# A change to a kernel

A Trainium2 kernel in raw Bass. Each change is traced through the code before it is run; then its result is given, and at the end why.

## The inputs

From the reference program:

~~~python
kernel_name = 'mk_cond_seq_d2_seqx_r4_4bc551'
~~~

The reference program's inputs, by name, type and shape:

~~~text
x: float32 [2, 1024, 288]
cond_1152: float32 [2, 288]
L0_cond_W_qkv: float32 [288, 864]
L0_cond_b_qkv: float32 [864]
L0_cond_W_proj: float32 [288, 288]
L0_cond_b_proj: float32 [288]
L0_cond_W_fc1: float32 [288, 1152]
L0_cond_b_fc1: float32 [1152]
L0_cond_W_fc2: float32 [1152, 288]
L0_cond_b_fc2: float32 [288]
L0_cond_W_ada: float32 [288, 1728]
L0_cond_b_ada: float32 [1728]
L1_cond_qkv_w: float32 [288, 864]
L1_cond_qkv_b: float32 [864]
L1_cond_proj_w: float32 [288, 288]
L1_cond_proj_b: float32 [288]
L1_cond_fc1_w: float32 [288, 1152]
L1_cond_fc1_b: float32 [1152]
L1_cond_fc2_w: float32 [1152, 288]
L1_cond_fc2_b: float32 [288]
L1_cond_ada_w: float32 [288, 1728]
L1_cond_ada_b: float32 [1728]
~~~

## The kernel

This version passes the check below. Parts that the changes do not touch are left out, as marked.

~~~python
from contextlib import ExitStack
import concourse.bass as bass
from concourse import mybir
F32 = mybir.dt.float32
F16 = mybir.dt.float16
BF16 = mybir.dt.bfloat16
ALU = mybir.AluOpType
ACT = mybir.ActivationFunctionType
AX = mybir.AxisListType
P = 128
B, L, C = 2, 1024, 288
H, D = 16, 18
FF = 4 * C
NT = B * L // P
TB = L // P
KB = 2
R = C - KB * P
EPS = 1e-6
HS, WS = 16.0, 64.0
UN = 1.0 / (HS * WS)
HG = 4
NG = B * H // HG
# ... lines 23 to 31 left out
def hidden_blocks_kernel(nc, x, cond, qkv_w, qkv_b, proj_w, proj_b, fc1_w, fc1_b, fc2_w, fc2_b,
                         ada_w, ada_b, identity, ones_rows, lo_rows, max_rows, zeros, out):
    gelus = [ACT.Gelu_apprx_tanh, ACT.Gelu]
    with ExitStack() as ctx:
# ... lines 36 to 138 left out
        w_high, w_masked = sem("w_high"), sem("w_masked")
# ... lines 140 to 154 left out
        max_mm, max_done, neg_done, split_done = (sem("max_mm"), sem("max_done"), sem("neg_done"),
                                                  sem("split_done"))
        parts_ready, max_turned, max_row = sem("parts_ready"), sem("max_turned"), sem("max_row")
        scores_ready, probs_ready, pv_done = sem("scores_ready"), sem("probs_ready"), sem("pv_done")
        o_copied, o_turned, recip_done, o_ready = (sem("o_copied"), sem("o_turned"), sem("recip_done"),
                                                   sem("o_ready"))
        proj_mm, proj_y, x_mid = sem("proj_mm"), sem("proj_y"), sem("x_mid")
        fc1_mm, g_ready, g_hi, g_split = sem("fc1_mm"), sem("g_ready"), sem("g_hi"), sem("g_split")
        fc2_mm, fc2_y, fc2_g, x_new = sem("fc2_mm"), sem("fc2_y"), sem("fc2_g"), sem("x_new")
        out_done = sem("out_done")
        N_CONST = 8
        CONSTS = 16 * 4
        FULL, MIXED = 1, 6
        def weight_jobs(l):
            jobs = []
            for w, b, dst, n, done in ((qkv_w[l], qkv_b[l], w_qkv, NW_QKV, (qkv_mm, NT * l)),
                                       (proj_w[l], proj_b[l], w_proj, C, (proj_mm, NT * l)),
                                       (fc1_w[l], fc1_b[l], w_fc1, NW_FC1, (fc1_mm, 4 * FT * l))):
                for k in range(KB):
                    jobs.append(([(slice(0, P), w[k * P:(k + 1) * P, :])], n, dst[:, k, :], dst[:, KB + k, :], done))
                src = [(slice(R * i, R * i + R), w[KB * P:C, :]) for i in range(3)]
                src += [(slice(3 * R + i, 3 * R + i + 1), b.rearrange("(a n) -> a n", a=1)) for i in range(2)]
                src += [(slice(3 * R + 2, P), zeros[0:R - 2, 0:n])]
                jobs.append((src, n, dst[:, 4, :], None, done))
            fc2_v = fc2_w[l].rearrange("(f p) n -> p f n", p=P)
            for f0, f1 in ((0, 4), (4, 8), (8, 9)):
                n = (f1 - f0) * C
                jobs.append(([(slice(0, P), fc2_v[:, f0:f1, :])], n,
                             w_fc2[:, 0, f0:f1, :].rearrange("p f n -> p (f n)"),
                             w_fc2[:, 1, f0:f1, :].rearrange("p f n -> p (f n)"), (fc2_mm, NT * l)))
            return jobs
# ... lines 186 to 198 stand in the diff
        def raw(l, i):
            if (l, i) in ACT_JOBS[1:QKV_JOBS]:
                return stacks[:].rearrange("p a m h n -> p (a m h n)").bitcast(F32)[:, NW_QKV * (i - 1):NW_QKV * i]
            return w_raw[:, 0:JOBS[l][i][1]]
        def loaded(l, i):
            if (l, i) in ACT_JOBS[0:QKV_JOBS]:
                return w_first[i], 16 * len(JOBS[l][i][0])
            jobs = (JOBS[0] + JOBS[1])[QKV_JOBS:NJ * l + i + 1]
            return w_in, 16 * sum(len(job[0]) for job in jobs)
        def scaled(l, i):
            return sum(2 + (JOBS[a][b][3] is None) for a, b in ACT_JOBS[0:ACT_JOBS.index((l, i)) + 1])
        SLOTS = 2 * KT
        FIRST_SIDE, END_SIDE, M_SLOT = 1, SLOTS - 2, SLOTS - 2
        side = []
        for j in range(HG):
            for i in range(2 * TB):
                if i in (4, 8) and j + 1 < HG:
                    side.append(("T", i // 4 - 1, j + 1))
                side.append(("S", j, i // 2, i % 2))
        cut = [len(side) * n // (END_SIDE - FIRST_SIDE) for n in range(END_SIDE - FIRST_SIDE + 1)]
        def slot_side(n):
            if n == 0:
                return [("T", 0, 0), ("T", 1, 0)], [], []
            if n == M_SLOT:
                return [], [], [("M",)]
            if n > M_SLOT:
                return [], [], []
            steps = side[cut[n - FIRST_SIDE]:cut[n - FIRST_SIDE + 1]]
            between, after = (len(steps) + 1) // 3, len(steps) // 3
            before = len(steps) - between - after
            return steps[:before], steps[before:before + between], steps[before + between:]
# ... lines 230 to 244 left out
        def attended(l, t):
            if l and (not isinstance(t, int) or t >= TB):
# ... lines 247 to 249 left out
        @block.sync
        def _(sp):
            def load_ada(l):
                if l:
                    sp.wait_ge(part_step, 2 * PSTEPS * NG * l)
                sp.dma_start(ada_w_sb, ada_w[l].rearrange("(k p) n -> p k n", p=96)).then_inc(ada_in, 16)
                sp.dma_start(ada_b_sb, ada_b[l].rearrange("(a n) -> a n", a=1).to_broadcast([P, 6 * C])
                             ).then_inc(ada_in, 16)
            with nc.allow_non_contiguous_dma(reason="576 numbers"):
                for b in range(B):
                    sp.dma_start(cond_t[:].rearrange("p (k b) -> p k b", b=B)[:, :, b],
                                 cond[b].rearrange("(k p) -> p k", p=96)).then_inc(cond_in, 16)
            sp.dma_start(ident[:], identity).then_inc(const_in, 16)
            sp.dma_start(ones_raw[:], ones_rows).then_inc(const_in, 16)
            sp.dma_start(max_raw[:], max_rows).then_inc(const_in, 16)
            sp.dma_start(lo_row[:], lo_rows).then_inc(const_in, 16)
            load_ada(0)
            x_v = x.rearrange("b (t p) n -> p (b t) n", p=P)
            for q in range(4):
                sp.dma_start(x_sb[:, 4 * q:4 * q + 4, :], x_v[:, 4 * q:4 * q + 4, :]).then_inc(x_in, 16)
            def load_weights(l, lo, hi):
                for i in range(lo, hi):
                    if NJ * l + i >= QKV_JOBS:
                        sp.wait_ge(w_ready, NJ * l + i)
                    for rows, src in JOBS[l][i][0]:
                        dst = raw(l, i)[rows, :]
                        if len(src.shape) == 3:
                            dst = dst.rearrange("p (f n) -> p f n", n=C)
                        sp.dma_start(dst, src).then_inc(loaded(l, i)[0], 16)
            load_weights(0, 0, 1)
            sp.dma_start(fc2_bias[:], fc2_b[0].rearrange("(a n) -> a n", a=1).to_broadcast([P, C])
                         ).then_inc(fc2_bias_in, 16)
# ... lines 282 to 292 stand in the diff
                    sp.dma_start(turned_out[b, :, t * P:(t + 1) * P, :].rearrange("h p d -> p h d"),
                                 v_sb[:, TB * b + t, :, 0:D]).then_inc(o_stored, 16)
                    if b:
                        sp.wait_ge(o_stored, 16 * (TB * b + t + 1))
                        rows = turned_out[b].rearrange("(T e) (a r) d -> e a T (r d)", e=2, r=H)
                        for e in range(2):
                            p0, n = P // 2 * e + P // H * t, P // H
                            sp.dma_start(qk_sb[p0:p0 + n, 0:TB, 0:C], rows[e, n * t:n * (t + 1)]
                                         ).then_inc(o_loaded_1, 16)
                if b == 0:
                    sp.wait_ge(o_stored, 16 * TB)
                    rows = turned_out[b].rearrange("h (a r) d -> (h a) (r d)", r=H).rearrange(
                        "(t p) (h d) -> p t h d", p=P, h=H)
                    for t in range(TB):
                        sp.dma_start(v_sb[:, t, :, 0:D], rows[:, t]).then_inc(o_loaded, 16)
            o_v = out.rearrange("b (t p) n -> p (b t) n", p=P)
            for c in range(4):
                sp.wait_ge(x_new, NT + 4 * c + 4)
                sp.dma_start(o_v[:, 4 * c:4 * c + 4, :], x_sb[:, 4 * c:4 * c + 4, :]).then_inc(out_done, 16)
            sp.wait_ge(out_done, 64)
        @block.gpsimd
        def _(pool):
            steps = [0]
            def chain(ins):
                steps[0] += 1
                ins.then_inc(w_step, 1)
# ... lines 319 to 328 stand in the diff
                        chain(nc.gpsimd.tensor_scalar(w_mask[:, 0:n], dst_hi, lo_row[:, 0:1], None, ALU.mult))
                        last = nc.gpsimd.tensor_tensor(dst_hi, w_raw[:, 0:n], w_mask[:, 0:n], ALU.subtract)
                    else:
                        last = nc.gpsimd.tensor_tensor(dst_lo, w_raw[:, 0:n], dst_hi, ALU.subtract)
                    last.then_inc(w_ready, 1)
            def finish_weights(l, i):
                _, n, dst_hi, dst_lo, _ = JOBS[l][i]
                pool.wait_ge(w_scaled, scaled(l, i))
                if dst_lo is None:
                    last = nc.gpsimd.tensor_tensor(dst_hi, raw(l, i), w_mask[:, 0:n], ALU.subtract)
                else:
                    last = nc.gpsimd.tensor_tensor(dst_lo, raw(l, i), dst_hi, ALU.subtract)
                last.then_inc(w_ready, 1)
            def head_step(s, u):
                if not isinstance(s, int) or 0 <= s - 6 < NT:
                    t = s - 6
                    pool.wait_ge(ev_mult, t + 1)
                    for i in range(2):
                        low = ev_low[:, H // 4 * C * i:H // 4 * C * (i + 1)]
                        nc.gpsimd.tensor_tensor(low, low, ev_high[i], ALU.add).then_inc(ev_paired, 1)
                t = s - 3
                if not isinstance(s, int) or 0 <= t < NT:
                    pool.wait_ge(qk_ready, NT + t + 1)
                    if not isinstance(s, int) or t > 1:
                        pool.wait_ge(qk_summed, t - 1)
                if not isinstance(s, int) or 2 <= s < NT:
                    pool.wait_ge(hi_ready[0], NT + s + 1)
                    nc.gpsimd.tensor_tensor(hs[u][:, 1, :], hn[u], hs[u][:, 0, :], ALU.subtract
                                            ).then_inc(lo_ready[0], 1)
                if not isinstance(s, int) or 0 <= t < NT:
                    multiply_slices(nc.gpsimd, t, qk_single[1 - u], D - POOLED, D, SINGLES - POOLED)
                    if not isinstance(s, int) or t > 0:
# ... lines 361 to 369 left out
            def cut_parts(src, m, order, n):
                st = stage[:, m].rearrange("p t h s -> p (t h) s")
                src4 = src.rearrange("p t (h d) -> p t h d", d=D)
# ... lines 373 to 376 left out
                first = [order.index(i) for i in (1, 2, 3)]
# ... lines 378 to 389 left out
                last = nc.gpsimd.tensor_tensor(at(first[2]), rs, at(first[1]), ALU.subtract)
                for part in range(PARTS):
# ... lines 392 to 395 left out
                    for lo, hi in pieces:
                        zeros_in = zero_col[:].unsqueeze(1).to_broadcast([P, TB * HG, hi - lo])
                        last = nc.gpsimd.tensor_tensor(at(part, lo, hi), at(f, lo, hi), zeros_in, ALU.add)
                last.then_inc(part_step, 1)
            def add_projection(l, t):
# ... lines 401 to 403 left out
                if l and isinstance(t, int) and t > 1:
# ... lines 405 to 415 left out
                    cut_parts(qk_sb[:, TB * u:TB * (u + 1), cols], m, order, 2 * n + m)
                if first_round:
                    pool.wait_ge(v_ready, NT * l + TB * (u + 1))
                else:
                    pool.wait_ge(pv_done, SLOTS * (n - 1))
                nc.gpsimd.tensor_tensor(v_group[:, u, :, :, 0:D + 1],
                                        v_sb[:, TB * u:TB * (u + 1), bass.ds(p * HG, HG), :],
                                        zero_col[:].unsqueeze(1).unsqueeze(1).to_broadcast([P, TB, HG, D + 1]),
                                        ALU.add).then_inc(vg_ready, 1)
            chain(nc.gpsimd.memset(power[:], -0.5))
            chain(nc.gpsimd.memset(zero_col[:], 0.0))
            pool.wait_ge(const_in, CONSTS)
            pool.wait_ge(stat_ready, NT)
            nc.gpsimd.tensor_tensor(rstd[:].unsqueeze(2), mean_var[:, :, 1:2],
                                    power[:].unsqueeze(1).to_broadcast([P, NT, 1]), ALU.pow).then_inc(rstd_ready, NT)
            for i in range(QKV_JOBS):
                finish_weights(0, i)
            for l in range(2):
                if l == 0:
                    for u in range(2):
                        group_parts(l, 0, u, True)
                    with pool.Fori(1, HG) as p:
                        for u in range(2):
                            group_parts(l, p, u, False)
                    split_weights(0, QKV_JOBS, FC1_JOBS)
                else:
                    for s in range(NT + LAG + 1):
                        if s == FIRST:
                            with pool.Fori(FIRST // 2, LAST // 2) as i:
                                for u in range(2):
                                    head_step(2 * i + u, u)
# ... lines 447 to 454 stand in the diff
                stats = 2 * NT * l + NT
                first = 2
                if l == 0:
                    add_projection(0, 0)
                    add_projection(0, 1)
                else:
                    first = TB - 3
                with pool.Fori(first, NT) as t:
                    add_projection(l, t)
                    invert(t - 2, stats + t - 2)
                for t in (NT - 2, NT - 1):
                    invert(t, stats + t)
                def add_mlp(t):
                    n = NT * l + t
                    pool.wait_ge(fc2_y, n + 1)
                    nc.gpsimd.tensor_tensor(y_sb[:, t % 2, :], y_sb[:, t % 2, :], ada[:, t // TB, 5, :],
                                            ALU.mult).then_inc(fc2_g, 1)
                    pool.wait_ge(fc2_g, n + 1)
                    nc.gpsimd.tensor_tensor(x_sb[:, t, :], x_sb[:, t, :], y_sb[:, t % 2, :],
                                            ALU.add).then_inc(x_new, 1)
                add_mlp(0)
                with pool.Fori(1, NT) as t:
                    add_mlp(t)
                    if l == 0:
                        invert(t - 1, stats + NT + t - 1)
                if l == 0:
                    invert(NT - 1, stats + 2 * NT - 1)
        @block.vector
        def _(dve):
            dve.wait_ge(const_in, CONSTS)
            nc.vector.tensor_copy(ident16[:], ident[:])
# ... lines 486 to 525 left out
            def scale_ada(l):
                src = ada_next if l else ada
                dve.wait_ge(ada_sum, 4 * B * (l + 1))
                nc.vector.tensor_scalar(ada[:, :, 0:4:3, :], src[:, :, 0:4:3, :], HS, None, ALU.mult)
                last = nc.vector.tensor_scalar(ada[:, :, 1:5:3, :], src[:, :, 1:5:3, :], 1.0, HS,
                                               ALU.add, ALU.mult)
                if l:
                    last = nc.vector.tensor_copy(ada[:, :, 2, :], src[:, :, 2, :])
                last.then_inc(ada_ready, 1)
# ... lines 535 to 556 left out
                dve.wait_ge(split_done, 3 * g + 3)
                nc.vector.tensor_tensor(at[:, :, :, 2], rest, at[:, :, :, 1], ALU.subtract
                                        ).then_inc(parts_ready, 1)
            def place_maxima(g, par, bk):
                dve.wait_ge(max_turned, g + 1)
                for j in range(HG):
                    nc.vector.tensor_copy(stacks[MR:MR + MROWS, par, 1, j, :],
                                          bank16(bk, BF16)[MR:MR + MROWS, :]).then_inc(max_row, 1)
            def normalise_o(g, p, u, c, bk):
                o = bank(bk).rearrange("p (k d) -> p k d", d=VW)
                dve.wait_ge(o_turned, QC * g + c + 1)
                nc.vector.reciprocal(o_recip[:, c].unsqueeze(2), o[:, :, D:D + 1]).then_inc(recip_done, 1)
                dve.wait_ge(recip_done, QC * g + c + 1)
                t0, n = TB * u + TB // QC * c, TB // QC
                nc.vector.tensor_tensor(
                    v_sb[:, t0:t0 + n, bass.ds(p * HG, HG), 0:D],
                    o[:, :, 0:D].rearrange("p (t h) d -> p t h d", h=HG),
                    o_recip[:, c].rearrange("p (t h) -> p t h", h=HG).unsqueeze(3).to_broadcast([P, n, HG, D]),
                    ALU.mult).then_inc(o_ready, 1)
            def side_slot(g, par, n, bk, done):
                for step in steps_of(n):
                    if step[0] == "T" and step[1:] in BY_DVE:
                        _, m, j = step
                        dve.wait_ge(stack_turned, NT_STEPS * g + TURNS.index((m, j)) + 1)
                        nc.vector.tensor_copy(stacks[0:SK, par, m, j, :], bank16(side_bank(bk), BF16)[0:SK, :]
                                              ).then_inc(stack_by_dve, 1)
                    elif step[0] == "S":
                        reduce_scores(g, done, side_bank(bk))
                        done += 1
                        if done == NS_STEPS:
                            split_maxima(g)
                    elif step[0] == "M":
# ... lines 589 to 605 stand in the diff
            def attention_half(l, p, u, bk, with_side, first):
# ... lines 607 to 614 stand in the diff
                    if n == O_SLOTS[1] and not first:
                        normalise_o(g - 1, p if u else p - 1, 1 - u, 1, side_bank(bk))
                        bk += 1
                    if with_side:
                        bk, done = side_slot(g + 1, 1 - u, n, bk, done)
                return bk
            def attention():
                bk, done = 0, 0
                for n in range(SLOTS):
                    bk, done = side_slot(0, 0, n, bk, done)
                bk = attention_half(0, 0, 0, bk, True, True)
                attention_half(0, 0, 1, bk, True, False)
                with dve.Fori(1, HG - 1) as p:
                    bk = attention_half(0, p, 0, 0, True, False)
                    attention_half(0, p, 1, bk, True, False)
                bk = attention_half(0, HG - 1, 0, 0, True, False)
                bk = attention_half(0, HG - 1, 1, bk, False, False)
                normalise_o(NG - 1, HG - 1, 1, 1, side_bank(bk))
            def take_projection(l, t, u, peeled):
                n = NT * l + t
                dve.wait_ge(proj_mm, n + 1)
                if not peeled:
                    dve.wait_ge(x_mid, n - 1)
                nc.vector.scalar_tensor_tensor(y_sb[:, u, :], bank(2 + u)[:, 0:C], UN, ada[:, t // TB, 2, :],
                                               ALU.mult, ALU.mult).then_inc(proj_y, 1)
            def proj_low(l, t, u):
                dve.wait_ge(hi_ready[1], NT * l + t + 1)
                nc.vector.scalar_tensor_tensor(hs[u][:, 1, :].rearrange("p (h d) -> p h d", d=D),
                                               attended(l, t), HS,
                                               hs[u][:, 0, :].rearrange("p (h d) -> p h d", d=D),
                                               ALU.mult, ALU.subtract).then_inc(lo_ready[1], 1)
            def proj_step(l, s, u):
                def inside(lag):
                    return not isinstance(s, int) or 0 <= s - lag < NT
# ... lines 649 to 656 left out
                if inside(3):
                    take_projection(l, s - 3, 1 - u, isinstance(s, int) and s - 3 < 2)
                elif inside(5):
                    nc.vector.memset(carrier[:], 0.0)
                if inside(5):
                    nc.vector.bn_aggr(mv[:, 0, :], bn[:, 0, :]).then_inc(stat_agg, 1)
                    dve.wait_ge(stat_agg, n + 1)
                    nc.vector.tensor_tensor(mean_var[:, s - 5, :], mv[:, 0, :], eps_pair[:], ALU.add
                                            ).then_inc(stat_ready, 1)
            def mlp_normalise(l, t, i):
                normalise(2, t, i % 2, NT * l + t, 2 * NT * l + NT + t, t // TB, 3)
            def mlp_chunk(l, c, last):
                for f in range(FT):
                    n = FT * (4 * l + c) + f
                    if not last and f % 2 == 0:
                        i = f // 2
                        if i:
                            low_part(2, i - 1, NT * l + 4 * (c + 1) + i - 1)
                        if i < 4:
                            mlp_normalise(l, 4 * (c + 1) + i, i)
                    dve.wait_ge(g_hi, n + 1)
                    nc.vector.scalar_tensor_tensor(gs[:, f, 1, :], g_sb[f % 2], HS, gs[:, f, 0, :],
                                                   ALU.mult, ALU.subtract).then_inc(g_split, 1)
                if last and l == 0:
                    scale_ada(1)
                    for t in range(2):
                        normalise(0, t, t, NT + t, 2 * NT + t, 0, 0)
                    for t in range(2):
                        low_part(0, t, NT + t)
                for i in range(4 + 2):
                    if i < 4:
                        n = NT * l + 4 * c + i
                        dve.wait_ge(fc2_mm, n + 1)
                        if i > 1 or l or not isinstance(c, int) or c:
# ... lines 691 to 699 stand in the diff
                        statistics(t, 2 * NT * (l + 1) + t)
            def multiply_qk(t, u):
                if not isinstance(t, int) or t:
                    dve.wait_ge(qk_paired, t)
                dve.wait_ge(qk_ready, NT + t + 1)
                multiply_slices(nc.vector, t, qk_prod, 0, 2 * PAIRS)
                if not isinstance(t, int) or t > 1:
                    dve.wait_ge(qk_summed, t - 1)
                multiply_slices(nc.vector, t, qk_single[u], 2 * PAIRS, D - POOLED).then_inc(qk_mult, 1)
            def subtract_maxima(t):
                sums = bank(6)[:, 0:H * H].rearrange("p (h k) -> p h k", h=H)
                dve.wait_ge(qk_summed, t + 1)
                nc.vector.tensor_reduce(head_max, sums, AX.X, ALU.max).then_inc(head_top, 1)
                if not isinstance(t, int) or t:
                    dve.wait_ge(head_exp, t)
                dve.wait_ge(head_top, t + 1)
                nc.vector.tensor_tensor(head_s, sums, head_max.unsqueeze(2).to_broadcast([P, H, H]),
                                        ALU.subtract).then_inc(head_sub, 1)
            def weigh_v(t, u):
                e = head_e[u].rearrange("p h k -> p k h")
                dve.wait_ge(v_ready, NT + t + 1)
                dve.wait_ge(head_exp, t + 1)
                nc.vector.tensor_reduce(head_sum[u], head_e[u], AX.X, ALU.add).then_inc(head_total, 1)
                def part(dst, k0, k1):
                    n = k1 - k0
                    return nc.vector.tensor_tensor(
                        dst.rearrange("p (k h d) -> p k h d", k=n, h=H),
                        e[:, k0:k1].unsqueeze(3).to_broadcast([P, n, H, D]),
                        v_sb[:, t, k0:k1, 0:D].unsqueeze(2).to_broadcast([P, n, H, D]), ALU.mult)
                if not isinstance(t, int) or t:
                    dve.wait_ge(ev_paired, 2 * t)
                part(ev_high[0], H // 2, 3 * H // 4)
# ... lines 732 to 734 left out
                if not isinstance(t, int) or t:
# ... lines 736 to 743 left out
            def head_step(s, u):
                def inside(lag):
                    return not isinstance(s, int) or 0 <= s - lag < NT
                if inside(0) and (not isinstance(s, int) or s > 1):
# ... lines 748 to 759 left out
                                      ).then_inc(cond_ready, 1)
            dve.wait_ge(silu_ready, 1)
            spread_cond()
            dve.wait_ge(x_in, 16 * 4)
            for t in range(NT):
                nc.vector.bn_stats(bn_first[:, t, :], x_sb[:, t, :]).then_inc(stat_raw, 1)
            dve.wait_ge(stat_raw, NT)
            for t in range(NT):
                nc.vector.bn_aggr(mean_var[:, t, :], bn_first[:, t, :]).then_inc(stat_agg, 1)
            dve.wait_ge(stat_agg, NT)
            nc.vector.tensor_scalar(mean_var[:, :, 1:2], mean_var[:, :, 1:2], EPS, None, ALU.add
                                    ).then_inc(stat_ready, NT)
            add_ada_bias(0)
            scale_ada(0)
            for l in range(2):
                if l == 0:
                    for t in range(2):
                        qkv_tile(l, t, t)
                    with dve.Fori(1, TB) as i:
                        for u in range(2):
                            qkv_tile(l, 2 * i + u, u)
                    attention()
                    dve.wait_ge(part_step, 2 * PSTEPS * NG)
                    spread_cond()
                else:
                    dve.wait_ge(x_new, NT)
                    nc.vector.tensor_copy(ada[:, :, 5, :], ada_next[:, :, 5, :]).then_inc(gate_moved, 1)
                    dve.wait_ge(gate_moved, 1)
                    for s in range(FIRST):
                        head_step(s, s % 2)
                    with dve.Fori(FIRST // 2, LAST // 2) as i:
                        for u in range(2):
# ... lines 792 to 797 stand in the diff
                            proj_step(1, n, n % 2)
                    dve.wait_ge(o_loaded_1, 32 * TB)
                if l == 0:
                    for t in range(6):
                        proj_step(l, t, t % 2)
                with dve.Fori(TB // 2 if l else 3, TB - 2) as i:
                    for u in range(2):
                        proj_step(l, 2 * i + u, u)
                for t in range(NT - 4, NT + 5):
                    proj_step(l, t, t % 2)
                    i = t - (NT - 4)
                    if 1 < i < 6:
                        low_part(2, i - 2, NT * l + i - 2)
                    if i < 4:
                        mlp_normalise(l, i, i)
                dve.wait_ge(fc2_bias_in, 16 * (l + 1))
# ... lines 814 to 820 stand in the diff
        @block.scalar
        def _(act):
            act.wait_ge(cond_in, 16 * B)
# ... lines 824 to 837 stand in the diff
                    chain(nc.scalar.activation(w_mask[:, 0:n], dst_hi, ACT.Copy, scale=lo_row[:, 0:1]))
            def head_step(s, u):
                def inside(lag):
                    return not isinstance(s, int) or 0 <= s - lag < NT
                if isinstance(s, int) and s < 2:
                    if s == 0:
                        high_part(0, 0, NT, 2)
                        high_part(0, 1, NT + 1, 2)
                elif inside(0):
                    high_part(0, u, NT + s, 2)
                if inside(2):
                    take_qkv(1, s - 2, u)
                if inside(0):
                    take_hT(0, u, NT + s, hT[u])
                if inside(4):
                    t = s - 4
                    if not isinstance(s, int) or t > 1:
                        act.wait_ge(ev_mult, t - 1)
                    act.wait_ge(head_sub, t + 1)
                    nc.scalar.activation(head_e[u].rearrange("p h k -> p (h k)"),
                                         head_s.rearrange("p h k -> p (h k)"), ACT.Exp).then_inc(head_exp, 1)
            act.wait_ge(const_in, CONSTS)
            for i in range(QKV_JOBS):
                scale_weights(0, i)
            def high_part(ph, i, n, gap):
                act.wait_ge(h_ready[ph], n + 1)
                if gap:
                    act.wait_ge(turned[ph], n + 1 - gap)
                nc.scalar.activation(parts_of(ph, i)[:, 0, :], hn[i % 2], ACT.Copy).then_inc(hi_ready[ph], 1)
            def take_hT(ph, u, n, dst):
                act.wait_ge(turned[ph], n + 1)
                nc.scalar.activation(dst, bank16(u, F16)[:, 0:5 * P].rearrange("p (k n) -> p k n", k=5),
                                     ACT.Copy).then_inc(hT_ready[ph], 1)
            def take_qkv(l, t, u):
                act.wait_ge(qkv_mm, NT * l + t + 1)
                if l and isinstance(t, int) and t == 0:
# ... lines 874 to 917 left out
            def attention_half(l, p, u, bk, with_side, first):
                g, k = NG * l + 2 * p + u, 0
                for n in range(SLOTS):
                    exponents(g, n, first and n < 2, first, isinstance(g, int) and g == 1)
# ... lines 922 to 938 left out
            def proj_step(l, s, u):
                if not isinstance(s, int) or s < NT:
                    if not isinstance(s, int) or l or s > 1:
# ... lines 942 to 944 left out
                if not isinstance(s, int) or s:
                    take_hT(1, 1 - u, NT * l + s - 1, hT[1 - u])
            def mlp_chunk(l, c, last):
                t1 = 4 * (c + 1)
                for f in range(FT):
                    n = FT * (4 * l + c) + f
                    act.wait_ge(fc1_mm, n + 1)
                    if l or not isinstance(c, int) or c or f > 1:
                        act.wait_ge(g_split, n if f == 0 else n - 1)
                    nc.scalar.activation(g_sb[f % 2], bank(2 + f % 2), gelus[l], scale=UN).then_inc(g_ready, 1)
                    if f == 0 and (l or not isinstance(c, int) or c):
                        act.wait_ge(fc2_mm, NT * l + 4 * c)
                    act.wait_ge(g_ready, n + 1)
                    nc.scalar.activation(gs[:, f, 0, :], g_sb[f % 2], ACT.Copy, scale=HS).then_inc(g_hi, 1)
                    if not last and f % 2 == 1:
                        high_part(2, f // 2, NT * l + t1 + f // 2, 4)
                if not last:
                    for i in range(4):
                        take_hT(2, MLP_BANKS[i], NT * l + t1 + i, h2T[:, :, P * i:P * (i + 1)])
            for l in range(2):
                if l == 0:
                    for t in range(2):
                        qkv_tile(l, t, t, True)
                    with act.Fori(1, TB) as i:
                        for u in range(2):
                            qkv_tile(l, 2 * i + u, u, False)
                    for u in range(2):
                        take_qkv(l, NT - 2 + u, u)
                    attention()
                    act.wait_ge(o_ready, QC * NG)
                else:
                    for s in range(NT + LAG + 1):
                        if s == FIRST:
                            with act.Fori(FIRST // 2, LAST // 2) as i:
                                for u in range(2):
                                    head_step(2 * i + u, u)
# ... lines 981 to 988 stand in the diff
                            proj_step(1, n, n % 2)
                    act.wait_ge(o_loaded_1, 32 * TB)
                if l == 0:
                    for t in range(2):
                        proj_step(l, t, t)
                with act.Fori(TB // 2 if l else 1, TB - 2) as i:
                    for u in range(2):
                        proj_step(l, 2 * i + u, u)
                for i in range(6):
                    if i < 5:
                        proj_step(l, NT - 4 + i, i % 2)
                    if 0 < i < 5:
                        high_part(2, i - 1, NT * l + i - 1, 4 if l else 0)
                    if i > 1:
                        take_hT(2, FIRST_BANKS[i - 2], NT * l + i - 2, h2T[:, :, P * (i - 2):P * (i - 1)])
                mlp_chunk(l, 0, False)
                with act.Fori(1, 3) as c:
                    mlp_chunk(l, c, False)
                mlp_chunk(l, 3, True)
        @block.tensor
        def _(pe):
            def turn(ph, u, n, first, parts=None, banks=2):
                pe.wait_ge(lo_ready[ph], n + 1)
                if not first:
                    pe.wait_ge(hT_ready[ph], n + 1 - banks)
                at = bank16(u, F16)
                both = parts or hs[u]
                for s in range(2):
                    for k in range(KB):
                        blk = KB * s + k
                        nc.tensor.transpose(at[:, blk * P:(blk + 1) * P], both[:, s, k * P:(k + 1) * P], ident16[:])
# ... lines 1020 to 1035 left out
            def head_step(s, u):
                def inside(lag):
                    return not isinstance(s, int) or 0 <= s - lag < NT
                if inside(2):
                    qkv_mms(1, s - 2, u, isinstance(s, int) and s - 2 < 2)
                if inside(6):
                    t = s - 6
                    if not isinstance(s, int) or t:
# ... lines 1044 to 1050 left out
                if inside(0):
                    turn(0, u, NT + s, isinstance(s, int) and s < 2)
                if inside(3):
                    t = s - 3
                    if not isinstance(s, int) or t:
# ... lines 1056 to 1063 left out
            def stack_taken(g, m, j):
                mine = [turn for turn in TURNS if (turn in BY_DVE) == ((m, j) in BY_DVE)]
                return (stack_by_dve if (m, j) in BY_DVE else stack_by_act), len(mine) * g + mine.index((m, j)) + 1
            def side_step(g, par, step, count, bk, freed):
                sem_freed, value = freed
                pe.wait_ge(sem_freed, value)
                if step[0] == "T":
                    _, m, j = step
                    k = count["T"]
# ... lines 1073 to 1078 left out
                    count["T"] += 1
                    return stack_taken(g, m, j)
                if step[0] == "S":
                    _, j, t, half = step
                    k = count["S"]
# ... lines 1084 to 1090 left out
                    count["S"] += 1
# ... lines 1092 to 1129 left out
            def attention_half(l, p, u, bk, recent, with_side, last, first):
                g, count = NG * l + 2 * p + u, {"T": 0, "S": 0}
                def side(steps, bk):
                    for step in steps:
                        freed = side_step(g + 1, 1 - u, step, count, side_bank(bk), recent.pop(0))
# ... lines 1135 to 1137 left out
                for n in range(SLOTS):
# ... lines 1139 to 1152 left out
                    else:
                        if not last:
                            scores(g + 1, 1 - u, 0, 0, False)
                        weigh(g, u, n, first)
                        if not last:
                            scores(g + 1, 1 - u, 0, 1, False)
                return bk
            def attention():
                bk, count = 0, {"T": 0, "S": 0}
                recent = [(hT_ready[0], NT - 1), (hT_ready[0], NT), (ada_sum, 4 * B)]
                for n in range(SLOTS):
                    for step in steps_of(n):
                        recent.append(side_step(0, 0, step, count, side_bank(bk), recent.pop(0)))
# ... lines 1166 to 1191 left out
            def proj_step(l, s, u):
                if not isinstance(s, int) or s > 1:
                    proj_mms(l, s - 2, u, isinstance(s, int) and s < 4)
                turn(1, u, NT * l + s, isinstance(s, int) and s < 2)
            def mlp_chunk(l, c, last):
                pe.wait_ge(hT_ready[2], NT * l + 4 * (c + 1))
                for f in range(FT):
                    n = FT * (4 * l + c) + f
                    if l or not isinstance(c, int) or c or f > 1:
# ... lines 1201 to 1205 left out
                if not last:
# ... lines 1207 to 1209 left out
                for i in range(4):
                    n = NT * l + 4 * c + i
                    if l or not isinstance(c, int) or c or i > 1:
# ... lines 1213 to 1235 left out
            for l in range(2):
                if l:
                    pe.wait_ge(fc2_y, NT * l)
                if l == 0:
# ... lines 1240 to 1242 left out
                    pe.wait_ge(w_ready, QKV_JOBS)
# ... lines 1244 to 1254 left out
                else:
                    pe.wait_ge(w_ready, NJ + QKV_JOBS)
# ... lines 1257 to 1261 left out
                    for s in range(LAST, NT + LAG + 1):
                        head_step(s, s % 2)
                        for n in early_proj(s):
                            if n == 0:
                                pe.wait_ge(w_ready, NJ + PROJ_JOBS)
                            proj_step(1, n, n % 2)
                if l == 0:
                    pe.wait_ge(w_ready, PROJ_JOBS)
# ... lines 1270 to 1283 left out
                pe.wait_ge(w_ready, NJ * (l + 1))
# ... lines 1285 to 1325 left out
~~~

## The check

Each version is built for the chip and then run in the instruction-level simulator with its race detector on. The run must end, and the outputs must be finite and agree with the reference within bounds. A version can fail by a data race, a semaphore race, a deadlock, NaN or inf, wrong values, a read of memory that it has not written, or a refusal by the build. The simulator fills memory that was never written with NaN and refuses most reads of bytes that still belong to an earlier tile. The race detector takes semaphore waits and drains, with what follows from them, as order. Queue order serves between TensorE's matmuls and transposes, except in the row-tile case below; on another engine it does not order a compute instruction's write after an earlier compute instruction's read, whatever the distance. It also counts as data races, when nothing orders them, two engines on one PSUM bank and 32-partition quadrant, reads included; two matmuls from different row tiles of one tiling mode into one bank and quadrant; and two Pool instructions in which different Q7 cores both read or both write the same 16 partitions, the cores being counted from each operand's start partition. A wait on an engine's compute instruction covers its earlier compute instructions. Most reads of SBUF or PSUM bytes last written under another tensor's name are refused, padding included.

## Change 1, to the kernel above

~~~diff
--- before.py
+++ after.py
@@ -186,13 +186,14 @@
         JOBS = [weight_jobs(l) for l in range(2)]
         NJ = len(JOBS[0])
         QKV_JOBS, PROJ_JOBS, FC1_JOBS = 3, 6, 9
-        ACT_JOBS = [(0, i) for i in range(QKV_JOBS)] + [(1, i) for i in range(QKV_JOBS, NJ)]
+        ACT_JOBS = [(0, i) for i in range(QKV_JOBS)]
         LAST_JOB_SLOTS = (2, 6, 10)
-        NEXT_JOBS_AT = (0, 2)
+        QKV_JOBS_AT = (0, 2)
+        PROJ_JOBS_AT = (1, 2, 3)
         LAG = 6
         FIRST, LAST = 8, NT
         PEELED = [n for n in range(NT + LAG + 1) if n < FIRST or n >= LAST]
-        JOB_AT = {PEELED[i + 1]: QKV_JOBS + i for i in range(NJ - QKV_JOBS)}
+        JOB_AT = {NT + 1 + i: PROJ_JOBS + i for i in range(NJ - PROJ_JOBS)}
         def early_proj(s):
             first = NT + 2
             return (2 * (s - first), 2 * (s - first) + 1) if first <= s < first + TB // 2 else ()
@@ -282,11 +283,11 @@
             load_weights(0, 1, NJ)
             load_ada(1)
             load_weights(1, 0, QKV_JOBS)
-            load_weights(1, QKV_JOBS, QKV_JOBS + 1)
+            load_weights(1, QKV_JOBS, PROJ_JOBS)
             sp.wait_ge(fc2_y, NT)
             sp.dma_start(fc2_bias[:], fc2_b[1].rearrange("(a n) -> a n", a=1).to_broadcast([P, C])
                          ).then_inc(fc2_bias_in, 16)
-            load_weights(1, QKV_JOBS + 1, NJ)
+            load_weights(1, PROJ_JOBS, NJ)
             for b in range(B):
                 for t in range(TB):
                     sp.wait_ge(head_o, TB * b + t + 1)
@@ -319,10 +320,8 @@
                 pool.wait_ge(w_step, steps[0])
             def split_weights(l, first, end):
                 for i in range(first, end):
-                    src, n, dst_hi, dst_lo, (done, count) = JOBS[l][i]
+                    _, n, dst_hi, dst_lo, _ = JOBS[l][i]
                     pool.wait_ge(*loaded(l, i))
-                    if l:
-                        pool.wait_ge(done, count)
                     chain(nc.gpsimd.tensor_scalar(w_raw[:, 0:n], w_raw[:, 0:n], WS, None, ALU.mult))
                     chain(nc.gpsimd.tensor_copy(dst_hi, w_raw[:, 0:n]))
                     if dst_lo is None:
@@ -447,8 +446,6 @@
                         if s not in PEELED:
                             continue
                         head_step(s, s % 2)
-                        if s in JOB_AT:
-                            finish_weights(1, JOB_AT[s])
                         for n in early_proj(s - 1):
                             if n > 2:
                                 add_projection(1, n - 3)
@@ -589,17 +586,20 @@
                         place_maxima(g, par, side_bank(bk))
                     bk += 1
                 return bk, done
-            def split_weights(l, i, k):
+            jobs_done = {"high": 0, "masked": 0}
+            def split_weights(l, i):
                 src, n, dst_hi, dst_lo, (done, count) = JOBS[l][i]
                 dve.wait_ge(*loaded(l, i))
                 if l:
                     dve.wait_ge(done, count)
                 nc.vector.tensor_scalar(dst_hi, raw(l, i), WS, None, ALU.mult).then_inc(w_high, 1)
-                dve.wait_ge(w_high, k + 1)
+                jobs_done["high"] += 1
+                dve.wait_ge(w_high, jobs_done["high"])
                 if dst_lo is None:
                     nc.vector.tensor_scalar(w_mask[:, 0:n], dst_hi, lo_row[:, 0:1], None, ALU.mult
                                             ).then_inc(w_masked, 1)
-                    dve.wait_ge(w_masked, 1)
+                    jobs_done["masked"] += 1
+                    dve.wait_ge(w_masked, jobs_done["masked"])
                     dst_lo, dst_hi = dst_hi, w_mask[:, 0:n]
                 nc.vector.scalar_tensor_tensor(dst_lo, raw(l, i), WS, dst_hi, ALU.mult, ALU.subtract
                                                ).then_inc(w_ready, 1)
@@ -607,8 +607,7 @@
                 g, done = NG * l + 2 * p + u, 0
                 for n in range(SLOTS):
                     if not with_side and n in LAST_JOB_SLOTS:
-                        k = LAST_JOB_SLOTS.index(n)
-                        split_weights(0, FC1_JOBS + k, k)
+                        split_weights(0, FC1_JOBS + LAST_JOB_SLOTS.index(n))
                     if n == O_SLOTS[0]:
                         normalise_o(g, p, u, 0, side_bank(bk))
                         bk += 1
@@ -691,9 +690,10 @@
                             dve.wait_ge(x_new, n - 1)
                         nc.vector.scalar_tensor_tensor(y_sb[:, i % 2, :], bank(4 + i % 2)[:, 0:C], UN,
                                                        fc2_bias[:], ALU.mult, ALU.add).then_inc(fc2_y, 1)
-                    if l == 0 and isinstance(c, int) and c == 0 and i in NEXT_JOBS_AT:
-                        k = NEXT_JOBS_AT.index(i)
-                        split_weights(1, k, NJ - FC1_JOBS + k)
+                    if l == 0 and isinstance(c, int) and c == 0 and i in QKV_JOBS_AT:
+                        split_weights(1, QKV_JOBS_AT.index(i))
+                    if last and l == 0 and i in PROJ_JOBS_AT:
+                        split_weights(1, QKV_JOBS + PROJ_JOBS_AT.index(i))
                     if i > 1 and l == 0:
                         t = 4 * c + i - 2
                         dve.wait_ge(x_new, NT * l + t + 1)
@@ -792,6 +792,8 @@
                             head_step(2 * i + u, u)
                     for s in range(LAST, NT + LAG + 1):
                         head_step(s, s % 2)
+                        if s in JOB_AT:
+                            split_weights(1, JOB_AT[s])
                         for n in early_proj(s):
                             if n == 0:
                                 dve.wait_ge(o_loaded, 16 * TB)
@@ -814,7 +816,7 @@
                 mlp_chunk(l, 0, False)
                 if l == 0:
                     add_ada_bias(1)
-                    split_weights(1, 2, NJ - FC1_JOBS + 2)
+                    split_weights(1, len(QKV_JOBS_AT))
                 with dve.Fori(1, 3) as c:
                     mlp_chunk(l, c, False)
                 mlp_chunk(l, 3, True)
@@ -824,14 +826,12 @@
             nc.scalar.activation(silu_t[:], cond_t[:], ACT.Silu).then_inc(silu_ready, 1)
             steps = [0]
             def scale_weights(l, i):
-                src, n, dst_hi, dst_lo, (done, count) = JOBS[l][i]
+                _, n, dst_hi, dst_lo, _ = JOBS[l][i]
                 def chain(ins):
                     steps[0] += 1
                     ins.then_inc(w_scaled, 1)
                     act.wait_ge(w_scaled, steps[0])
                 act.wait_ge(*loaded(l, i))
-                if l:
-                    act.wait_ge(done, count)
                 chain(nc.scalar.activation(raw(l, i), raw(l, i), ACT.Copy, scale=WS))
                 chain(nc.scalar.activation(dst_hi, raw(l, i), ACT.Copy))
                 if dst_lo is None:
@@ -981,8 +981,6 @@
                         if s not in PEELED:
                             continue
                         head_step(s, s % 2)
-                        if s in JOB_AT:
-                            scale_weights(1, JOB_AT[s])
                         for n in early_proj(s):
                             if n == 0:
                                 act.wait_ge(o_loaded, 16 * TB)
~~~

### Trace

1. The diff, hunk by hunk.
   - Constants: `ACT_JOBS` shrinks to layer 0 jobs 0..2. `NEXT_JOBS_AT` becomes `QKV_JOBS_AT`. `PROJ_JOBS_AT = (1, 2, 3)` is new. `JOB_AT` becomes `{NT + 1 + i: PROJ_JOBS + i ...}`.
   - SP: layer 1 jobs 3..5 load before the `fc2_bias` reload, and jobs 6..11 after it.
   - Pool: `split_weights` loses its `if l` wait, and `finish_weights(1, ...)` leaves the head steps.
   - DVE: `split_weights` counts `w_high` and `w_masked` through `jobs_done`. It is called in attention (layer 0 jobs 9..11), in MLP chunk 0 (0, 1), after chunk 0 (2), in the last chunk (3..5) and in head steps (6..11).
   - ACT: `scale_weights` loses its layer 1 wait and its head-step calls.

2. Numbers. `weight_jobs` gives qkv 0..2, proj 3..5, fc1 6..8 and fc2 9..11, so NJ = 12. NT = 16, TB = 8, LAG = 6. The old `PEELED` is 0..7 then 16..22, so the old map put jobs 3..9 at s = 1..7, job 10 at s = 16 and job 11 at s = 17. The new map is s = 17:6, 18:7, 19:8, 20:9, 21:10, 22:11. The DVE tail loop `range(LAST, NT + LAG + 1)` is 16..22, so every job has a call.

3. Do the removed waits matter? Pool's `split_weights` is called only as `split_weights(0, QKV_JOBS, FC1_JOBS)`, and ACT's `scale_weights` only with l = 0. The `if l` branches were dead for the calls that remain. `scaled(0, i)` indexes only jobs still in `ACT_JOBS`, and `raw` uses `ACT_JOBS[1:QKV_JOBS]`, whose value is unchanged.

4. `w_high` values. Calls are traced once each: the attention half with `with_side` False yields 1, 2, 3. Chunk 0 yields 4, 5. Job (1, 2) yields 6, with `w_masked` 1. The last chunk yields 7, 8, 9, with `w_masked` 2 at job 5. The head steps yield 10..15, with `w_masked` 3 at job 8. The old `NJ - FC1_JOBS + k` gave 3 + k for layer 1, so the existing values are the same. No call sits in a `Fori` body: chunk 0 and chunk 3 are Python calls, and the middle chunks pass a non-integer c with `last` False.

5. Is the `w_mask` rewrite by job 5 ordered after job 2's read? The read is in the `scalar_tensor_tensor` that raises `w_ready` to 15. SP's load of (1, 3) waits for `NJ * l + i` = 15, and DVE waits on that DMA through `loaded(1, 3)`. The chain through SP supplies the order that the Vector queue does not. Job 8 has the same chain through later loads.

6. Last chunk of layer 0, run by hand.
   - i = 1: `fc2_y` is issued, then job 3. Its load needs `w_ready` 15, which job 2 gave. Its `done` wait is `proj_mm >= 16`, all of layer 0's projection, so overwriting `w_proj` is safe.
   - i = 2: job 4. SP needs `w_ready >= 16`, given by job 3.
   - i = 3: `fc2_y` reaches 16, then job 5 needs `w_ready >= 17`, given by job 4.
   SP is not at its `fc2_y` wait before these three loads, because `load_weights(1, QKV_JOBS, PROJ_JOBS)` comes first. `w_ready` ends at 18. SP then passes `sp.wait_ge(fc2_y, NT)`, reloads `fc2_bias` and loads job 6 on `w_ready >= 18`. This part makes progress.

7. Operand legality: the DVE forms for jobs 3..11 are those already used for layer 0's fc2 and layer 1's qkv jobs, with fp32 scalars and SBUF operands. fc1 jobs wait `fc1_mm >= 36` and fc2 jobs `fc2_mm >= 16`, both reached in layer 0.

8. Does SP get past its weight loads in time? SP is one program. `load_weights(1, PROJ_JOBS, NJ)` stands before `for b in range(B)`, whose body waits `head_o`, issues the `turned_out` stores, and at the end of b = 0 issues the eight loads `.then_inc(o_loaded, 16)`. Inside the load loop each i waits `sp.wait_ge(w_ready, NJ * l + i)`: job 7 needs 19, job 8 needs 20, job 9 needs 21, job 10 needs 22, job 11 needs 23. So the first store cannot be issued until job 10 has been split, which is now at DVE's s = 21.

9. What does DVE need before s = 21? `early_proj(s)` has `first = NT + 2` = 18, and at s = 18 returns (0, 1). The DVE loop at s = 18 is: `head_step(18, 0)`, then `split_weights(1, JOB_AT[s])` for job 7, then for n = 0 `dve.wait_ge(o_loaded, 16 * TB)`, that is 128.
   - s = 17: job 6 makes `w_ready` 19; SP loads job 7.
   - s = 18: job 7 makes `w_ready` 20; SP loads job 8 and then stops at `w_ready >= 21` for job 9.
   - DVE stops at `o_loaded >= 128`.
   Job 8 is loaded, but its split is DVE code at s = 19, after that wait. `w_ready` stays at 20, SP stays in the load loop, and no `turned_out` store or `o_loaded` DMA is issued.

10. Could another engine break the cycle? Layer 1's `w_ready` increments now come only from DVE's `split_weights`; Pool and ACT lost their layer 1 calls. The printed increments of `o_loaded` are SP's, after the load loop. In the earlier version job 10 was finished at s = 16, so SP left the loop before DVE reached s = 18. The move to s = 17..22 straddles the wait.

11. Forecast. The weight arithmetic, buffer reuse and job counts hold through the last chunk of layer 0. In layer 1 a circular wait follows on every schedule: DVE at s = 18 on `o_loaded`, SP on `w_ready >= 21`. PE and ACT also run dry behind them. No earlier race was found on the printed lines, so a deadlock is the forecast.

Verdict before the run: it deadlocks (chance of passing: 3 in 100).

### Result

The version deadlocked.

~~~text
DeadlockException: Deadlock detected!
simulate(): machine quiescent with 49 timeline(s) still parked — deadlock:
  core 0 I-10585: parked on SemWait { wait: SyncWait { sync_type: semaphore, id: 150, ant_name: Some("lo_ready1"), wait_mode: sem_ge_imm, wait_value: Some(17), wait_reg: None }, receive_overhead_ns: 29 }
  core 0 I-140
~~~

## Trying a fix

Step 9 finds it. `lo_ready1` at 17 is likely PE's `turn(1, ...)` for tile 0 (`NT + 0 + 1`), fed by `proj_low` behind DVE's `o_loaded` wait; the message is cut. Job 10 must be split before s = 18; the earlier slots 4..7, 16, 17 supply that.

~~~diff
--- before.py
+++ after.py
@@ -194,5 +194,5 @@
         FIRST, LAST = 8, NT
         PEELED = [n for n in range(NT + LAG + 1) if n < FIRST or n >= LAST]
-        JOB_AT = {NT + 1 + i: PROJ_JOBS + i for i in range(NJ - PROJ_JOBS)}
+        JOB_AT = {PEELED[PROJ_JOBS - QKV_JOBS + 1 + i]: PROJ_JOBS + i for i in range(NJ - PROJ_JOBS)}
         def early_proj(s):
             first = NT + 2
@@ -788,4 +788,6 @@
                     for s in range(FIRST):
                         head_step(s, s % 2)
+                        if s in JOB_AT:
+                            split_weights(1, JOB_AT[s])
                     with dve.Fori(FIRST // 2, LAST // 2) as i:
                         for u in range(2):
~~~

Jobs 6 to 9 now follow s = 4 to 7, and jobs 10 and 11 follow s = 16 and 17. `w_ready` reaches 23 at s = 16, so SP leaves its loads before DVE waits for `o_loaded`. Every call stays outside `Fori`, so `w_high` still ends at 15 and `w_masked` at 3. These slots are the passing version's own, which limits buffer risk; a race around the earlier projection jobs could still have been hidden. Chance of passing: 85 in 100.

The patched version passed the check.

The run confirms, in the simulator and on no chip, that the new slots end the deadlock; no further fault showed. It cures the fault: SP can finish its loads without DVE passing `o_loaded`. The patch gives up the placement at s = 17..22, but the splits stay on DVE. "must be split before s = 18" holds only while SP keeps its order; a split at s = 18 ahead of the wait, with jobs 8 and 9 split before it, would also serve.

## Why change 1 failed

A wait is unsatisfiable when what meets it stands, in another program, behind a wait that only code after the first wait can meet. The rule follows from program order within each engine and the semaphore counts.

Before the change, Pool finished job 10 at s = 16, with no printed `o_loaded` wait before it, so SP could reach its stores while DVE waited.

A chip would hang too (not run): the Trainium skill's page on debugging hangs lists unsatisfiable waits as a cause.

The trace in hindsight. The forecast was right, by the right cause. Steps 8 and 9 decided it.

One claim in step 10 goes beyond the printed code: "SP left the loop before DVE reached s = 18". Nothing printed orders the two in the earlier version, and its safety did not need that order. The patched version does have it: DVE's split of job 11 at s = 17 waits for SP's last weight load.

The cut message shows neither the `o_loaded` wait nor the `w_ready` wait; the failing run together with the patched one, which moves only the splits, bears out that no left-out line breaks the cycle. The trace named no second fault, and the patched version showed none.

To carry over. When work that raises a semaphore moves to another engine's program, compare its new place with that engine's waits. Check whether the program that waits for those increments must get past them before it can issue what meets those waits.
